# A change to a kernel

A Trainium2 kernel in raw Bass. Each change is traced through the code before it is run; then its result is given, and at the end why.

## The inputs

The reference program's inputs, by name, type and shape:

~~~text
x: float32 [16, 128, 128]
ctx_1024: float32 [16, 128, 128]
g_xattn: float32 [2]
g_ffn: float32 [2]
L0_xattn_w_q: float32 [128, 128]
L0_xattn_b_q: float32 [128]
L0_xattn_w_k: float32 [128, 128]
L0_xattn_b_k: float32 [128]
L0_xattn_w_v: float32 [128, 128]
L0_xattn_b_v: float32 [128]
L0_xattn_w_o: float32 [128, 128]
L0_xattn_b_o: float32 [128]
L0_ffn_gate_w: float32 [128, 64]
L0_ffn_shared_gate_w: float32 [128, 1]
L0_ffn_shared_gate_up_w: float32 [128, 512]
L0_ffn_shared_down_w: float32 [256, 128]
L0_ffn_expert_gate_up_w: float32 [64, 128, 128]
L0_ffn_expert_down_w: float32 [64, 64, 128]
L1_xattn_Wq: float32 [128, 128]
L1_xattn_bq: float32 [128]
L1_xattn_Wk: float32 [128, 128]
L1_xattn_bk: float32 [128]
L1_xattn_Wv: float32 [128, 128]
L1_xattn_bv: float32 [128]
L1_xattn_Wo: float32 [128, 128]
L1_xattn_bo: float32 [128]
L1_ffn_W: float32 [128, 128]
L1_ffn_b: float32 [128]
L1_ffn_V_r: float32 [128, 32]
L1_ffn_C: float32 [128, 32]
~~~

## The kernel

This version passes the check below. Parts that the changes do not touch are left out, as marked.

~~~python
from contextlib import ExitStack
import numpy as np
import concourse.bass as bass
from concourse import mybir
F32 = mybir.dt.float32
F16 = mybir.dt.float16
BF16 = mybir.dt.bfloat16
I32 = mybir.dt.int32
I16 = mybir.dt.int16
ALU = mybir.AluOpType
ACT = mybir.ActivationFunctionType
AXX = mybir.AxisListType.X
P = 128
NB = 16
D = 128
T = NB * P
HEADS, DH = 16, 8
G = 4
J = 4
SCALE = float(DH) ** -0.5
EXPERTS, TOPK, CAP = 64, 8, 64
FE = 64
FS = 256
SLOTS = EXPERTS * CAP
EG = 16
NG = EXPERTS // EG
DIG = 8
# ... lines 28 to 34 stand in the diff
    c = np.zeros((P, NCONST), np.float32)
    p = np.arange(P)
    c[:, C_ID:C_ID + P] = np.eye(P)
    c[:, C_TRI:C_TRI + P] = p[:, None] < p[None, :]
    for j in range(J):
        c[:, C_QUAD + j] = p // 32 == j
    c[:, C_OWN:C_OWN + EG] = p[:, None] % EG == np.arange(EG)[None, :]
    c[:, C_DIG:C_DIG + DIG] = np.arange(DIG)
    c[:, C_TOK:C_TOK + NB] = p[:, None] + P * np.arange(NB)[None, :] + 1
    c[:, C_TOK8:C_TOK8 + NB] = TOPK * (p[:, None] + P * np.arange(NB)[None, :]) - TOPK * np.arange(NB)[None, :] - 1
    return c
def program(nc, x, ctx, consts, wqkvo, bcol, brow, gates, gate_w, sgu, sdown, egu, edown,
            ffn_wt, ffn_vt, ffn_ct, out):
    with ExitStack() as es:
        def sb(name, shape, dt=F32):
            return es.enter_context(nc.sbuf_tensor(name, shape, dt))
        def sem(name):
            return es.enter_context(nc.semaphore(name))
        bank = [es.enter_context(nc.psum_tensor(f"bank{i}", [P, 512], F32)) for i in range(8)]
# ... lines 54 to 59 left out
        NBO = 3 * D
        BIG = sb("BIG", [P, 8192])
        BR = BIG[:, 0:NBO]
        BR_rest = BIG[:, NBO:2 * NBO]
        BR_part = BIG[:, 2 * NBO:3 * NBO].bitcast(BF16).rearrange("p (k n) -> p k n", k=2)
        B3 = sb("B3", [P, NBO], BF16)
        GT = sb("GT", [P, 4])
        TH = sb("TH", [P, 4])
        ones_b = sb("ones_b", [P, P], BF16)
# ... lines 69 to 77 left out
        HL = sb("HL", [P, 2, 2, P], F16)
        SEL = sb("SEL", [P, 2, 2, G, P], F16)
        QS = sb("QS", [P, 512], F16)
        STORE_A = sb("STORE_A", [P, 2048])
        STORE_B = sb("STORE_B", [P, 2048])
        QM = STORE_A[:, :].bitcast(F16).rearrange("p (b g j q) -> p b g j q", b=2, g=G, j=J)
        KS = sb("KS", [P, 2, G, P], F16)
        VM = sb("VM", [P, 2, G, D])
        VM_p = VM[:, :, :, :].rearrange("p b g d -> p b (g d)")
        VM_blocks = [bass.AP(v.tensor, v.offset, [v.ap[0], [32, J], [D + DH, G], [1, DH]]) for v in (VM_p[:, 0, :], VM_p[:, 1, :])]
        NM = sb("NM", [P, G, J], BF16)
        E = STORE_B[:, :].rearrange("p (g n) -> p g n", g=G)
        RD = sb("RD", [P, D])
        CN = sb("CN", [P, 2, D])
        STATS = sb("STATS", [P, 2, 6])
        MV = sb("MV", [P, NB, 2])
        MV_now = sb("MV_now", [P, 2])
# ... lines 95 to 101 stand in the diff
        SGU = sb("SGU", [P, 2 * FS])
        SD = sb("SD", [P, 2, D])
        EGU = sb("EGU", [P, EXPERTS, 2 * FE])
        ED = sb("ED", [P, EXPERTS // 2, D])
        ROUTE = sb("ROUTE", [P, 4, NB, EXPERTS])
        LG = ROUTE[:, 0, :, :]
        LM = sb("LM", [P, NB, EXPERTS])
        MASK = sb("MASK", [P, NB, EXPERTS], BF16)
        POS = ROUTE[:, 1, :, :]
        COUNT = ROUTE[:, 2, :, :]
        SLOT3 = ROUTE[:, 3, :, :].rearrange("p n e -> p (n e)").bitcast(I16).rearrange("p (w n e) -> p w n e", w=2, n=NB)
        SLOT, HI = SLOT3[:, 0, :, :], SLOT3[:, 1, :, :]
        LOW = sb("LOW", [P, NB, EXPERTS], I16)
        TOP = sb("TOP", [P, NB, 8])
        SUMS = sb("SUMS", [P, NB])
        SG = sb("SG", [P, NB])
        HOT = BIG[:, :].bitcast(F16).rearrange("p (w n g s e) -> p w n g s e", w=2, n=NB, g=NG, s=DIG)
# ... lines 119 to 121 left out
        IDI = sb("IDI", [P, CH], I32)
        OWNP = sb("OWNP", [P, DIG, 2, EG])
        WD = sb("WD", [P, CH, 2])
        DST = sb("DST", [P, CH], I32)
        XG = STORE_A[:, :].rearrange("p (b s n) -> p b s n", b=2, s=DIG)
        TG = sb("TG", [P, 512])
        H1 = sb("H1", [P, 512])
        AH = sb("AH", [P, EG // 2, 2, CAP])
        YT = sb("YT", [P, DIG, DIG, EG // 2, 2])
        YS = ROUTE[:, :, :, :].rearrange("p a n e -> p (a n e)").rearrange("p (c d) -> p c d", d=D)
        TS_ = STORE_B[:, 0:1024].rearrange("p (c n) -> p c n", c=2)
        HS = STORE_B[:, 1024:2048].rearrange("p (c n) -> p c n", c=2)
        SH = sb("SH", [P, 4, D])
        PART = YS[:, 0:2 * TOPK, :].rearrange("p (b k) d -> p b (k d)", b=2)
        HALF = H1[:, :]
        QUARTER = TG[:, 0:256]
        YSUM = sb("YSUM", [P, 2, D])
        STATS_T = sb("STATS_T", [P, 2, 6])
        MV_T = sb("MV_T", [P, 2, 2])
# ... lines 141 to 146 stand in the diff
        WF = sb("WF", [P, D])
        FWT = sb("FWT", [P, D])
        FVC = sb("FVC", [32, 2, D])
        zrow = sb("zrow", [1, ROW])
        OT = EGU[:, 0:8, :].rearrange("p (b n) d -> p b n d", b=2)
        ld_con, ld_w, ld_b, ld_moe, ld_ffn = (sem(n) for n in ("ld_con", "ld_w", "ld_b", "ld_moe", "ld_ffn"))
        ld_shared = sem("ld_shared")
        ld_x = [sem(f"ld_x{m}") for m in range(4)]
        ld_w0, sel_zero, vm_zero, sel_set = sem("ld_w0"), sem("sel_zero"), sem("vm_zero"), sem("sel_set")
        cx_in = [sem("cx_in0"), sem("cx_in1")]
        const_set, dve_set, bias_mm, bias_set = sem("const_set"), sem("dve_set"), sem("bias_mm"), sem("bias_set")
        gates_done = sem("gates_done")
        max_mm, max_got, score_mm, exp_done, pv_mm = (sem(n) for n in ("max_mm", "max_got", "score_mm", "exp_done", "pv_mm"))
        xn_done, tr_mm, xc_done = sem("xn_done"), sem("tr_mm"), sem("xc_done")
        qk_mm, hi_done, split_done = sem("qk_mm"), sem("hi_done"), sem("split_done")
        qs_mm, q_stacked = sem("qs_mm"), sem("q_stacked")
        q_masked, q_masked3 = sem("q_masked"), sem("q_masked3")
        ks_mm, k_stacked = sem("ks_mm"), sem("k_stacked")
# ... lines 165 to 171 stand in the diff
            sem(n) for n in ("m_lg", "m_lgc", "m_top", "m_exp", "m_step", "m_mask", "m_less", "m_inv"))
        m_scan, m_w, m_dest, m_raw, m_slot = sem("m_scan"), sem("m_w"), sem("m_dest"), sem("m_raw"), sem("m_slot")
        m_pos, m_hot, m_ids, m_idx = sem("m_pos"), sem("m_hot"), sem("m_ids"), sem("m_idx")
        m_tab, m_tabw = sem("m_tab"), sem("m_tabw")
        g_in = [sem(f"g_in{g}") for g in range(NG)]
        g_tr, g_xt, g_up, g_tanh, g_h1, g_act, g_dn, g_yt, g_bk, g_ys, g_wd, g_own = (
            sem(n) for n in ("g_tr", "g_xt", "g_up", "g_tanh", "g_h1", "g_act", "g_dn", "g_yt", "g_bk", "g_ys", "g_wd", "g_own"))
        y_st = sem("y_st")
        h_mm, h_tanh, h_h1, h_act, h_dn, h_sh, h_x = (sem(n) for n in ("h_mm", "h_tanh", "h_h1", "h_act", "h_dn", "h_sh", "h_x"))
        p_in = [sem("p_in0"), sem("p_in1")]
        p_first, p_step, p_sum, p_x, p_stat, p_aggr, p_var, p_rs = (
            sem(n) for n in ("p_first", "p_step", "p_sum", "p_x", "p_stat", "p_aggr", "p_var", "p_rs"))
        f_mm, f_x = sem("f_mm"), sem("f_x")
        f_st = [sem("f_st0"), sem("f_st1")]
        x_v = x.rearrange("(n p) d -> p n d", p=P)
        ctx_v = ctx.rearrange("(n p) d -> n p d", p=P)
        out_v = out.rearrange("(m n p) d -> m p n d", p=P, n=4)
# ... lines 189 to 192 left out
        def wait(eng, semaphore, value):
            if isinstance(value, int) and value <= 0:
                return
            eng.wait_ge(semaphore, value)
        def over_batches(eng, layer, step, peeled=1):
# ... lines 198 to 207 left out
        def _(sp):
# ... lines 209 to 243 left out
            def parts_tile(i, p, n):
                if isinstance(n, int):
                    wait(sp, p_first, n - 1)
                else:
                    wait(sp, p_step, 2 * n - 7)
                sp.dma_start(PART[:, p, :], parts_v[i * 2 + p, :, :]).then_inc(p_in[p], 16)
            for p in range(2):
                parts_tile(0, p, p)
            for p in range(2):
                parts_tile(1, p, 2 + p)
                ctx_tile(1, p, NB + 2 + p, False)
            with sp.Fori(2, NB // 2) as i:
                for p in range(2):
                    parts_tile(i, p, i * 2 + p)
                    ctx_tile(i, p, i * 2 + (NB + p), False)
            for m in range(4):
                sp.wait_ge(f_x, m + 1)
                sp.dma_start(out_v[m], OT[:, m % 2, :, :]).then_inc(f_st[m % 2], 16)
            for s in f_st:
# ... lines 263 to 287 stand in the diff
                               ALU.add).then_inc(m_dest, 1)
            pool.wait_ge(m_exp, 4)
            pool.wait_ge(m_inv, 1)
            pool.tensor_tensor(TB[:, :, D:D + EXPERTS], LM[:, :, :],
                               SUMS[:, :].rearrange("p (n o) -> p n o", o=1).to_broadcast([P, NB, EXPERTS]),
                               ALU.mult).then_inc(m_w, 1)
            pool.wait_ge(zero_st, 16 * (NB + 1))
            pool.wait_ge(m_tabw, 32)
            for g in range(NG):
                pool.wait_ge(m_idx, 1)
                for s in range(DIG):
                    c = g * DIG + s
                    pool.indirect_dma_start(GA[:, c, :], None, table[:, :],
                                            bass.IndirectOffsetOnAxis(ap=IDI[:, c:c + 1], axis=0)).then_inc(g_in[g], 16)
            for g in range(NG):
                pool.wait_ge(g_wd, g + 1)
# ... lines 304 to 309 left out
            def tile_sum(i, p, n):
                pool.wait_ge(p_in[p], i * 16 + 16)
                wait(pool, p_sum, n - 2)
                pool.tensor_tensor(HALF[:, :], PART[:, p, 0:512], PART[:, p, 512:1024], ALU.add).then_inc(p_step, 1)
                pool.wait_ge(p_step, n * 2 - 3)
                pool.tensor_tensor(QUARTER[:, :], HALF[:, 0:256], HALF[:, 256:512], ALU.add).then_inc(p_step, 1)
                pool.wait_ge(p_step, n * 2 - 2)
                wait(pool, p_x, n - 1)
                pool.tensor_tensor(YSUM[:, p, :], QUARTER[:, 0:128], QUARTER[:, 128:256], ALU.add).then_inc(p_sum, 1)
            def tile_rsqrt(p, n):
                pool.wait_ge(p_var, n + 1)
                wait(pool, xn_done, n + (NB - 1))
                pool.tensor_tensor(RS_T[:, p, :], VAR_T[:, p, :], minus_half[:, 0:1], ALU.pow).then_inc(p_rs, 1)
            for p in range(2):
                tile_rsqrt(p, p)
                tile_sum(1, p, 2 + p)
            with pool.Fori(2, NB // 2) as i:
                for p in range(2):
                    tile_rsqrt(p, i * 2 + (p - 2))
# ... lines 329 to 336 stand in the diff
                pe.wait_ge(ld_w, 16)
                pe.wait_ge(ld_ffn, 48)
                for layer in range(2):
                    pe.matmul(bank[6][:, layer * D:(layer + 1) * D], BC[:, layer, 2:3].to_broadcast([P, P]),
                              W[:, layer, 3, :], start=True, stop=True)
                pe.matmul(bank[6][:, 2 * D:3 * D], FVC[:, 0, :], FVC[:, 1, :], start=True, stop=True).then_inc(bias_mm, 1)
            def transposes(layer, i, p, B, o=7):
                wait(pe, xn_done, B + 1)
                pe.wait_ge(cx_in[p], i * 16 + (NB // 2 * layer + 1) * 16)
                if o == 7:
                    wait(pe, split_done, B)
                    wait(pe, x_done, B - 3)
                pe.transpose(bank[o][:, 0:D], XN[:, p, :], ident)
                pe.transpose(bank[o][:, D:2 * D], CXB[:, p, :], ident).then_inc(tr_mm, 1)
            def v_project(layer, p, B, o=7):
                pe.matmul(bank[o][:, 0:D], XC[:, p, D:2 * D], W[:, layer, 2, :], start=True, stop=True).then_inc(v_mm, 1)
# ... lines 353 to 403 left out
            def o_project(layer, p, B, read, value):
# ... lines 405 to 408 left out
                pe.matmul(bank[7][:, 0:D], ones_b[:, :], B3[:, off:off + D], start=False, stop=True).then_inc(o_mm, 1)
# ... lines 410 to 423 left out
            def last_products(m):
                pe.wait_ge(e_xt, 4 + m + 1)
                for n in range(4):
# ... lines 427 to 429 left out
                    mm = pe.matmul(bank[m][:, n * P:(n + 1) * P], ones_b[:, :], B3[:, 2 * D:NBO],
# ... lines 431 to 433 left out
            def attention(layer):
# ... lines 435 to 445 left out
                    pe.wait_ge(sel_set, 1)
                q_stack(B0)
                pe.wait_ge(xc_done, B0 + 2)
                stack(1, ks_mm, 5)
                pe.wait_ge(v_done, B0 + 1)
                qk_project(layer, 1, B0 + 1, 6)
                if layer == 0:
                    pe.wait_ge(const_set, 9)
                pe.wait_ge(q_stacked, B0 + 1)
                q_stack(B0 + 1)
                max_pass(0, 0, B0)
                max_pass(0, 1, B0)
                scores(0, 0, B0)
                def step(i, p, B, last):
                    q = 1 - p
                    end = last and p == 1
# ... lines 462 to 468 stand in the diff
                            max_pass(q, g - 2, B + 1)
                        if g < 3:
# ... lines 471 to 476 stand in the diff
                            elif p == 0:
                                o_project(layer, q, B - 1, v_done, B + 2)
                            else:
                                o_project(layer, q, B - 1, x_done, B - 1)
                        if g > 0:
                            weighted(p, g - 1, B)
                        elif not first:
                            weighted(q, G - 1, B - 1)
                        if g == 0 and not end:
                            k_stack(B + 1)
                        if g == 0 and not last:
                            transposes(layer, i + 1, p, B + 2)
                        if g == 1 and not last:
                            qk_project(layer, p, B + 2)
                        if g == 1 and not end:
                            if last:
# ... lines 493 to 526 left out
            for t in range(7):
                pe.matmul(bank[6][:, (t + 1) * 64:512], ones_b[:, :], MASK[:, t:t + 1, :].to_broadcast([P, 7 - t, 64]),
# ... lines 529 to 532 left out
            for t in range(8):
                pe.matmul(bank[7][:, :], ones_b[:, :], MASK[:, t:t + 1, :].to_broadcast([P, 8, 64]),
# ... lines 535 to 547 left out
            for t in range(8, 15):
                pe.matmul(bank[7][:, (t - 7) * 64:512], ones_b[:, :], MASK[:, t:t + 1, :].to_broadcast([P, 15 - t, 64]),
# ... lines 550 to 555 left out
            def expert_in(g):
                pe.wait_ge(g_in[g], 16 * DIG)
                for h in range(2):
                    if g == 1:
                        pe.wait_ge(g_xt, h + 1)
                    elif g > 1:
# ... lines 562 to 622 left out
            expert_back(3)
            pe.wait_ge(g_yt, NG)
            shared_up(2, 0)
            pe.wait_ge(h_sh, 2)
            shared_up(2, 1)
            pe.wait_ge(h_act, 5)
            shared_down(2)
            shared_up(3, 0)
            pe.wait_ge(h_sh, 3)
            shared_up(3, 1)
            shared_down(3)
            pe.wait_ge(g_xt, 2 * NG)
            pe.wait_ge(g_ys, 2 * NG)
            attention(1)
            transposed_tiles(1, 3)
            last_products(3)
        @block.scalar
# ... lines 640 to 653 stand in the diff
                act.activation(XC[:, p, :], bank[o][:, 0:2 * D], ACT.Copy).then_inc(xc_done, 1)
            def values(p, B, o=7):
                wait(act, v_mm, B + 1)
                wait(act, pv_mm, B * 4 - 4)
                act.activation(VM_blocks[p], bank[o][:, 0:D].rearrange("p (j g d) -> p j g d", j=J, g=G),
                               ACT.Copy).then_inc(v_done, 1)
            def high_parts(layer, B, o=7):
                wait(act, qk_mm, B + 1)
                wait(act, ks_mm, B)
                act.activation(HL[:, 0, 0, :], bank[o][:, D:2 * D], ACT.Identity, bias=BC[:, layer, 0:1])
                act.activation(HL[:, 1, 0, :], bank[o][:, 2 * D:3 * D], ACT.Identity,
                               bias=BC[:, layer, 1:2]).then_inc(hi_done, 1)
            def q_stack_out(B):
                wait(act, qs_mm, B + 1)
                wait(act, q_masked, B)
                wait(act, q_masked3, B)
                act.activation(QS[:, :], bank[4][:, :], ACT.Copy).then_inc(q_stacked, 1)
# ... lines 671 to 686 left out
                act.activation(XNT[:, m * 512:(m + 1) * 512], bank[4][:, :], ACT.Copy).then_inc(e_xt, 1)
            def logits(m):
                act.wait_ge(zero_st, 16 * (NB + 1))
                act.wait_ge(m_lg, m + 1)
                v = bank[m][:, 0:260].rearrange("p (n e) -> p n e", n=4)
                act.activation(SG[:, 4 * m:4 * m + 4], v[:, :, EXPERTS], ACT.Copy)
                act.activation(LG[:, 4 * m:4 * m + 4, :], v[:, :, 0:EXPERTS], ACT.Copy).then_inc(m_lgc, 1)
            def attention(layer):
                B0 = NB * layer
                transposed(0, B0)
                if layer == 0:
                    act.wait_ge(vm_zero, 1)
                    act.wait_ge(ld_w0, 32)
                high_parts(layer, B0)
                values(0, B0, 6)
                transposed(1, B0 + 1, 5)
                q_stack_out(B0)
# ... lines 704 to 709 stand in the diff
                    q = 1 - p
                    for g in range(G):
                        if g == 0 and not end:
                            q_stack_out(B + 1)
                        if g == 1 and not end:
                            q_mask3(q, B + 1)
                        if g < 3:
                            exponentials(g + 1, B)
                        elif not end:
                            exponentials(0, B + 1)
                        if g == 0 and not end:
                            k_stack_out(q, B + 1)
                        if g == 0 and not last:
                            transposed(p, B + 2)
                        if g == 1 and not end:
                            values(q, B + 1)
# ... lines 726 to 733 left out
            def logit_exponentials(m):
                act.wait_ge(m_top, m + 1)
                for t in range(4 * m, 4 * m + 4):
                    ins = act.activation(LM[:, t, :], LG[:, t, :], ACT.Exp, bias=NTOP[:, t:t + 1])
                ins.then_inc(m_exp, 1)
# ... lines 739 to 744 left out
            act.activation(SG[:, :], SG[:, :], ACT.Tanh, scale=0.5).then_inc(m_less, 1)
# ... lines 746 to 754 left out
            def shared_tanh(m, c):
                act.wait_ge(h_mm, 4 * m + 2 * c + 1)
                wait(act, h_h1, 2 * (m - 1) + c + 1)
                act.activation(TS_[:, c, :], bank[4 * c][:, :], ACT.Tanh, scale=0.5).then_inc(h_tanh, 1)
# ... lines 759 to 764 left out
            def expert_tanh(g):
                act.wait_ge(g_up, g + 1)
                wait(act, g_h1, g)
                act.activation(TG[:, :], bank[2][:, :], ACT.Tanh, scale=0.5).then_inc(g_tanh, 1)
            def expert_out(g):
                act.wait_ge(g_dn, g + 1)
                wait(act, g_bk, 2 * g)
                for b in range(2):
                    ins = act.activation(YT[:, :, :, :, :].rearrange("p s a k u -> p (s a) k u")[:, :, 4 * b:4 * b + 4, :],
                                         bank[b][:, :].rearrange("p (k u n) -> p n k u", k=4, u=2), ACT.Copy)
                ins.then_inc(g_yt, 1)
# ... lines 776 to 778 left out
            expert_tanh(0)
            expert_in(1)
            expert_out(0)
            expert_tanh(1)
            expert_in(2)
            expert_out(1)
            expert_tanh(2)
            expert_in(3)
            expert_out(2)
            expert_tanh(3)
            expert_out(3)
            shared_tanh(2, 0)
            shared_tanh(2, 1)
            shared_tanh(3, 0)
            shared_tanh(3, 1)
            attention(1)
# ... lines 795 to 818 stand in the diff
                if layer == 0:
                    mean, scale = MV[:, b, 0:1], RS3[:, b, :]
                else:
                    dve.wait_ge(p_rs, B + (2 - NB))
                    mean, scale = MV_T[:, p, 0:1], RS_T[:, p, :]
                dve.tensor_scalar(XN[:, p, :], X[:, b, :], mean, scale, ALU.subtract, ALU.mult).then_inc(xn_done, 1)
            def tile_add(i, p, n):
                wait(dve, p_sum, n - 1)
                b = i * 2 + p
                dve.scalar_tensor_tensor(out=X[:, b, :], in0=YSUM[:, p, :], scalar=1.0, in1=X[:, b, :],
                                         op0=ALU.mult, op1=ALU.add).then_inc(p_x, 1)
            def before_tile_statistics(n):
                dve.wait_ge(p_x, n + 1)
                wait(dve, p_aggr, n - 1)
            def tile_statistics(i, p, n):
                dve.bn_stats(STATS_T[:, p, :], X[:, i * 2 + p, :]).then_inc(p_stat, 1)
            def before_tile_variance(n):
                dve.wait_ge(p_stat, n + 1)
                wait(dve, xn_done, n + (NB - 1))
            def tile_variance(p, n):
                dve.bn_aggr(MV_T[:, p, :], STATS_T[:, p, :]).then_inc(p_aggr, 1)
            def tile_variance_out(p, n):
                dve.wait_ge(p_aggr, n + 1)
                wait(dve, p_rs, n)
                dve.tensor_scalar(VAR_T[:, p, :], MV_T[:, p, 1:2], EPS, None, ALU.add).then_inc(p_var, 1)
            def input_statistics(lo, hi):
                for n in range(lo, hi + 1):
                    if n < hi:
                        if n >= 2:
                            dve.wait_ge(mv_done, n - 1)
                        dve.bn_stats(STATS[:, n % 2, :], X[:, n, :]).then_inc(stat_done, 1)
                    if n > lo:
                        dve.wait_ge(stat_done, n)
                        dve.bn_aggr(MV[:, n - 1, :], STATS[:, (n - 1) % 2, :]).then_inc(mv_done, 1)
# ... lines 853 to 859 stand in the diff
            dve.tensor_scalar(negid_b[:, :], ident, -1.0, None, ALU.mult).then_inc(dve_set, 1)
            dve.tensor_copy(tri_b[:, :], CON[:, C_TRI:C_TRI + P])
            dve.tensor_scalar(off_b[:, :], ident, -float(CAP), None, ALU.mult)
            dve.tensor_copy(DIGS[:, :, :, :], CON[:, C_DIG:C_DIG + DIG].rearrange("p (g s o) -> p g s o", g=1, o=1)
                            .to_broadcast([P, NG, DIG, EG])).then_inc(dve_set, 1)
            dve.wait_ge(sel_zero, 1)
            rows = ident.rearrange("p (j g d) -> p g j d", j=J, g=G)
            for part in range(2):
                for t in range(2):
                    for which, term in ((0, 2 * t + part), (1, 2 * part + t)):
                        out_rows = SEL[:, which, part, :, :].rearrange("p g (j t d) -> p g j t d", j=J, t=4)
                        ins = dve.tensor_copy(out_rows[:, :, :, term, :], rows)
            ins.then_inc(sel_set, 1)
            def output_biases():
                dve.wait_ge(bias_mm, 1)
# ... lines 875 to 886 stand in the diff
                dve.wait_ge(const_set, 9)
                dve.tensor_copy(B3[0:1, 0:NBO], BR_part[0:1, 0, :])
                dve.tensor_copy(B3[32:33, 0:NBO], BR_part[32:33, 1, :])
                dve.tensor_copy(B3[64:65, 0:NBO], BR[64:65, :]).then_inc(bias_set, 1)
            def maxima(g, B):
                wait(dve, max_mm, B * 4 + (g + 1))
                wait(dve, score_mm, B * 4 + (g - 3))
                dve.tensor_reduce(NM[:, g, :], bank[g % 2][:, :].rearrange("p (j k) -> p j k", j=J), AXX,
                                  ALU.max).then_inc(max_got, 1)
            def low_parts(layer, B, o=7):
                wait(dve, hi_done, B + 1)
                for which in range(2):
                    ins = dve.scalar_tensor_tensor(out=HL[:, which, 1, :], in0=bank[o][:, (1 + which) * D:(2 + which) * D],
                                                   scalar=BC[:, layer, which:which + 1], in1=HL[:, which, 0, :],
                                                   op0=ALU.add, op1=ALU.subtract)
                ins.then_inc(split_done, 1)
            def q_mask(p, B):
                wait(dve, q_stacked, B + 1)
                wait(dve, score_mm, B * 4 - 4)
                for j in range(J - 1):
                    ins = dve.tensor_scalar(QM[:, p, :, j, :], QS[:, :].rearrange("p (g q) -> p g q", g=G),
                                            CON[:, C_QUAD + j:C_QUAD + j + 1], None, ALU.mult)
                ins.then_inc(q_masked, 1)
# ... lines 910 to 913 left out
            def normalise_context(p, B):
                wait(dve, recip_done, B + 1)
                dve.tensor_tensor(CN[:, p, :], bank[5 + p][:, 0:D], RD[:, :], ALU.mult).then_inc(ctx_done, 1)
            def residual(layer, i, p, B):
                wait(dve, o_mm, B + 1)
                b = i * 2 + p
                dve.scalar_tensor_tensor(out=X[:, b, :], in0=bank[7][:, 0:D], scalar=TH[:, layer:layer + 1],
                                         in1=X[:, b, :], op0=ALU.mult, op1=ALU.add).then_inc(x_done, 1)
            def before_statistics(layer, B):
                wait(dve, x_done, B + 1)
                wait(dve, mv_done, B + (NB - 1))
            def before_mean_variance(layer, B):
                wait(dve, stat_done, B + (NB + 1))
                wait(dve, mv_done, B + NB)
            def statistics(layer, i, p, B):
                dve.bn_stats(STATS[:, p, :], X[:, i * 2 + p, :]).then_inc(stat_done, 1)
            def mean_variance(layer, i, p, B):
                dve.bn_aggr(MV_now[:, :], STATS[:, p, :]).then_inc(aggr_done, 1)
            def keep_mean_variance(layer, i, p, B):
                wait(dve, aggr_done, B + 1)
                dve.tensor_copy(MV[:, i * 2 + p, :], MV_now[:, :]).then_inc(mv_done, 1)
            routing_steps = [0]
            def link(ins):
# ... lines 937 to 947 stand in the diff
                ins.then_inc(e_xn, 1)
            def best(m):
                c = slice(4 * m, 4 * m + 4)
                dve.wait_ge(m_lgc, m + 1)
                for t in range(4 * m, 4 * m + 4):
                    ins = dve.max(TOP[:, t, :], LG[:, t, :])
                link(ins)
                for t in range(4 * m, 4 * m + 4):
                    ins = dve.match_replace(POS[:, t, :], TOP[:, t, :], LG[:, t, :], -3.0e38)
                dve.tensor_scalar(NTOP[:, c], TOP[:, c, 0], -1.0, None, ALU.mult).then_inc(m_top, 1)
                dve.wait_ge(m_top, m + 1)
                dve.tensor_tensor(MASK[:, c, :], POS[:, c, :], LG[:, c, :], ALU.not_equal).then_inc(m_mask, 1)
            def last_out(m):
                dve.wait_ge(f_mm, m + 1)
                if m >= 2:
                    dve.wait_ge(f_st[m % 2], 16)
                dve.scalar_tensor_tensor(out=OT[:, m % 2, :, :].rearrange("p n d -> p (n d)"), in0=bank[m][:, :],
                                         scalar=TH[:, 3:4], in1=X[:, 4 * m:4 * m + 4, :].rearrange("p n d -> p (n d)"),
                                         op0=ALU.mult, op1=ALU.add).then_inc(f_x, 1)
            next_work = (best, last_out)
            def attention(layer):
                B0 = NB * layer
                def first_sum(n):
                    dve.wait_ge(p_in[n], 16)
                    dve.tensor_reduce(YSUM[:, n, :], PART[:, n, :].rearrange("p (k d) -> p d k", k=TOPK), AXX,
                                      ALU.add).then_inc(p_first, 1)
# ... lines 974 to 996 left out
                def step(i, p, B, last):
                    q = 1 - p
                    end = last and p == 1
                    first = isinstance(i, int) and i == 0
                    one_back = i - 1 if p == 0 else i
                    alone = first and p == 0
                    arriving = layer == 1 and not last and not (isinstance(i, int) and B + 3 >= 2 * NB)
                    ni, n = i + 1 + p, B + (3 - NB)
                    for g in range(G):
# ... lines 1006 to 1011 left out
                        elif not end:
# ... lines 1013 to 1027 left out
                            if not first:
                                mean_variance(layer, i - 1, p, B - 2)
                                keep_mean_variance(layer, i - 1, p, B - 2)
                            if not alone:
                                normalise_context(q, B - 1)
                        if g == 2:
                            if not last:
                                low_parts(layer, B + 2)
                            if arriving:
                                tile_add(ni, q, n)
                        if g == 3:
                            if arriving:
                                tile_statistics(ni, q, n)
                                before_tile_variance(n)
                            if not alone:
                                residual(layer, one_back, q, B - 1)
                            if arriving:
# ... lines 1045 to 1051 stand in the diff
                            next_tiles(layer, 2)
                        if end and g == 3:
                            next_work[layer](0)
                        if layer == 0 and alone:
                            if g < 3:
                                dve.wait_ge(ld_x[g + 1], 16)
                                input_statistics(4 * g + 4, 4 * g + 8)
                            else:
                                output_biases()
# ... lines 1061 to 1069 stand in the diff
                reciprocals(1, B1)
                normalise_context(1, B1)
                for p in range(2):
                    if p == 1:
                        residual(layer, n, p, B1 - 1 + p)
                    before_statistics(layer, B1 - 1 + p)
                    statistics(layer, n, p, B1 - 1 + p)
# ... lines 1077 to 1083 stand in the diff
            best(2)
            flat = "p n e -> p (n e)"
            def slots(h):
                c = slice(8 * h, 8 * h + 8)
                dve.wait_ge(m_pos, h + 1)
                dve.tensor_scalar(SLOT[:, c, :].rearrange(flat), bank[6 + h][:, :], float(CAP), None,
                                  ALU.add).then_inc(m_slot, 1)
                dve.wait_ge(m_slot, h + 1)
                dve.tensor_scalar(LOW[:, c, :], SLOT[:, c, :], DIG - 1, None, ALU.bitwise_and)
                link(dve.tensor_scalar(HI[:, c, :], SLOT[:, c, :], 3, None, ALU.logical_shift_right))
            def one_hots(t):
                for w, digit in ((0, HI), (1, LOW)):
                    of_tile = digit[:, t, :].rearrange("p (g o e) -> p g o e", g=NG, o=1)
                    ins = dve.tensor_tensor(HOT[:, w, t, :, :, :], of_tile.to_broadcast([P, NG, DIG, EG]),
                                            DIGS[:, :, :, :], ALU.is_equal)
                ins.then_inc(m_raw, 1)
            slots(0)
# ... lines 1101 to 1106 left out
            dve.tensor_tensor_scan(COUNT[:, :, :].rearrange(flat), MASK[:, :, :].rearrange(flat),
                                   MASK[:, :, :].rearrange(flat), 0.0, ALU.add, ALU.bypass).then_inc(m_scan, 1)
            dve.wait_ge(m_less, 1)
            dve.tensor_tensor(TOPX[:, :, :], TOP[:, :, :], TOP[:, :, 0:1].to_broadcast([P, NB, TOPK]),
                              ALU.subtract).then_inc(m_less, 1)
            slots(1)
            for t in range(8, NB):
                one_hots(t)
                if t == 9:
                    dve.wait_ge(m_less, 3)
                    link(dve.tensor_reduce(SUMS[:, :], TOPX[:, :, :], AXX, ALU.add))
                    link(dve.reciprocal(SUMS[:, :], SUMS[:, :]))
                    dve.tensor_scalar(SUMS[:, :], SUMS[:, :], TH[:, 2:3], 0.5, ALU.mult, ALU.mult).then_inc(m_inv, 1)
            dve.wait_ge(m_ids, 1)
            own = CON[:, C_OWN:C_OWN + EG]
            link(dve.tensor_tensor(IDX[:, :, :, :], bank[5][:, :].rearrange("p (g s e) -> p g s e", g=NG, s=DIG),
                                   own.rearrange("p (o u e) -> p o u e", o=1, u=1).to_broadcast([P, NG, DIG, EG]), ALU.mult))
            link(dve.tensor_reduce(IDF[:, :].rearrange("p (g s) -> p g s", g=NG), IDX[:, :, :, :], AXX, ALU.add))
            dve.tensor_copy(IDI[:, :], IDF[:, :]).then_inc(m_idx, 1)
            link(dve.tensor_scalar(SG[:, :], SG[:, :], 0.25, 0.25, ALU.mult, ALU.add))
            def shared_hidden(m, c):
# ... lines 1128 to 1130 left out
                dve.scalar_tensor_tensor(out=HS[:, c, :], in0=TS_[:, c, :], scalar=1.0, in1=bank[4 * c][:, :],
                                         op0=ALU.add, op1=ALU.mult).then_inc(h_h1, 1)
                dve.wait_ge(h_h1, 2 * m + c + 1)
                dve.tensor_tensor(HS[:, c, :], HS[:, c, :], bank[4 * c + 1][:, :], ALU.mult).then_inc(h_act, 1)
            def shared_out(m):
                dve.wait_ge(h_dn, m + 1)
                wait(dve, h_x, m)
                dve.tensor_tensor(SH[:, :, :], bank[4][:, :].rearrange("p (n d) -> p n d", n=4),
                                  SG[:, 4 * m:4 * m + 4].rearrange("p (n o) -> p n o", o=1).to_broadcast([P, 4, D]),
                                  ALU.mult).then_inc(h_sh, 1)
                dve.wait_ge(h_sh, m + 1)
                dve.scalar_tensor_tensor(out=X[:, 4 * m:4 * m + 4, :], in0=SH[:, :, :], scalar=TH[:, 2:3],
                                         in1=X[:, 4 * m:4 * m + 4, :], op0=ALU.mult, op1=ALU.add).then_inc(h_x, 1)
            def slot_data(g):
                dve.wait_ge(g_in[g], 16 * DIG)
                mine = GA[:, g * DIG:(g + 1) * DIG, D:ROW].rearrange("p s (w e) -> p s w e", w=2)[:, :, :, EG * g:EG * g + EG]
                link(dve.tensor_tensor(OWNP[:, :, :, :], mine,
                                       own.rearrange("p (o u e) -> p o u e", o=1, u=1).to_broadcast([P, DIG, 2, EG]), ALU.mult))
                link(dve.tensor_reduce(WD[:, g * DIG:(g + 1) * DIG, :], OWNP[:, :, :, :], AXX, ALU.add))
                dve.tensor_copy(DST[:, g * DIG:(g + 1) * DIG], WD[:, g * DIG:(g + 1) * DIG, 1]).then_inc(g_wd, 1)
            def expert_hidden(g):
                dve.wait_ge(g_tanh, g + 1)
                dve.scalar_tensor_tensor(out=H1[:, :], in0=TG[:, :], scalar=1.0, in1=bank[2][:, :],
                                         op0=ALU.add, op1=ALU.mult).then_inc(g_h1, 1)
                dve.wait_ge(g_h1, g + 1)
                wait(dve, g_dn, g)
                for u in range(2):
                    r = slice(64 * u, 64 * u + 64)
                    ins = dve.tensor_tensor(AH[r, :, u, :], H1[r, :].rearrange("p (k n) -> p k n", k=EG // 2),
                                            bank[3][r, :].rearrange("p (k n) -> p k n", k=EG // 2), ALU.mult)
                ins.then_inc(g_act, 1)
            def weighted_outputs(g):
                for h in range(2):
                    dve.wait_ge(g_bk, 2 * g + h + 1)
                    c = g * DIG + 4 * h
                    dve.tensor_tensor(YS[:, c:c + 4, :], bank[6 + h][:, :].rearrange("p (s d) -> p s d", s=4),
                                      WD[:, c:c + 4, 0:1].to_broadcast([P, 4, D]), ALU.mult).then_inc(g_ys, 1)
# ... lines 1168 to 1232 left out
~~~

## The check

Each version is built for the chip and then run in the instruction-level simulator with its race detector on. The run must end, and the outputs must be finite and agree with the reference within bounds. A version can fail by a data race, a semaphore race, a deadlock, NaN or inf, wrong values, a read of memory that it has not written, or a refusal by the build. The simulator fills memory that was never written with NaN and refuses most reads of bytes that still belong to an earlier tile. The race detector takes semaphore waits and drains, with what follows from them, as order. Queue order serves between TensorE's matmuls and transposes, except in the row-tile case below; on another engine it does not order a compute instruction's write after an earlier compute instruction's read, whatever the distance. It also counts as data races, when nothing orders them, two engines on one PSUM bank and 32-partition quadrant, reads included; two matmuls from different row tiles of one tiling mode into one bank and quadrant; and two Pool instructions in which different Q7 cores both read or both write the same 16 partitions, the cores being counted from each operand's start partition. A wait on an engine's compute instruction covers its earlier compute instructions. Most reads of SBUF or PSUM bytes last written under another tensor's name are refused, padding included.

## Change 1, to the kernel above

~~~diff
--- before.py
+++ after.py
@@ -28,7 +28,6 @@
 CH = NG * DIG
 ROW = 256
 EPS = 1e-5
-RSQRT_SEED = float(0x5F3759DF)
 C_ID, C_TRI, C_QUAD, C_OWN, C_DIG, C_TOK, C_TOK8 = 0, 128, 256, 260, 276, 284, 300
 NCONST = 316
 def shape_constants():
@@ -95,7 +94,6 @@
         RS3 = sb("RS3", [P, NB, 1])
         RS = RS3[:, :, 0]
         VE = sb("VE", [P, NB])
-        NW = sb("NW", [P, 2, NB])
         TB = sb("TB", [P, NB, ROW])
         XNT = sb("XNT", [P, T])
         GW = sb("GW", [P, EXPERTS + 1])
@@ -141,6 +139,7 @@
         VAR_T = sb("VAR_T", [P, 2, 1])
         RS_T = sb("RS_T", [P, 2, 1])
         minus_half = sb("minus_half", [P, NB])
+        FIRST = sb("FIRST", [1, 1])
         NTOP = sb("NTOP", [P, NB])
         TOPX = sb("TOPX", [P, NB, TOPK])
         ZERO = PART[:, 0, :]
@@ -165,7 +164,7 @@
         v_mm, v_done = sem("v_mm"), sem("v_done")
         recip_done, ctx_done, o_mm, x_done, stat_done, mv_done = (
             sem(n) for n in ("recip_done", "ctx_done", "o_mm", "x_done", "stat_done", "mv_done"))
-        aggr_done, rs_step = sem("aggr_done"), sem("rs_step")
+        aggr_done, funcs_set = sem("aggr_done"), sem("funcs_set")
         zero_set, zero_st = sem("zero_set"), sem("zero_st")
         e_var, e_rs, e_xn, e_tr, e_xt = (sem(n) for n in ("e_var", "e_rs", "e_xn", "e_tr", "e_xt"))
         m_lg, m_lgc, m_top, m_exp, m_step, m_mask, m_less, m_inv = (
@@ -263,25 +262,28 @@
                 sp.wait_ge(s, 32)
         @block.gpsimd
         def _(pool):
+            def rsqrt_of_variances(turn, lo, hi):
+                pool.wait_ge(e_var, turn)
+                pool.tensor_tensor(RS[:, lo:hi], VE[:, lo:hi], minus_half[:, lo:hi], ALU.pow).then_inc(e_rs, 1)
             pool.memset(ones_b[:, :], 1.0).then_inc(const_set, 1)
+            pool.memset(minus_half[:, :], -0.5).then_inc(p_rs, 1)
             pool.memset(SEL[:, :, :, :, :], 0.0).then_inc(sel_zero, 1)
             pool.memset(VM[:, :, :, :], 0.0).then_inc(vm_zero, 1)
+            pool.wait_ge(p_rs, 1)
+            rsqrt_of_variances(1, 0, 4)
             pool.memset(ones_d[:, :, :], 0.0).then_inc(const_set, 1)
             pool.wait_ge(const_set, 2)
             for g in range(G):
                 pool.memset(ones_d[:, g, g * DH:(g + 1) * DH], 1.0).then_inc(const_set, 1)
             pool.memset(B3[:, :], 0.0).then_inc(const_set, 1)
             pool.memset(zrow[:, :], float(T * TOPK)).then_inc(const_set, 1)
-            pool.memset(minus_half[:, :], -0.5).then_inc(p_rs, 1)
             pool.memset(AH[:, :, :, :], 0.0).then_inc(const_set, 1)
             pool.memset(ZERO, 0.0).then_inc(zero_set, 1)
             pool.wait_ge(const_set, 9)
             pool.memset(zrow[:, 0:D + EXPERTS], 0.0).then_inc(zero_set, 1)
-            def rsqrt_of_variances(turn, lo, hi):
-                pool.wait_ge(e_var, turn)
-                pool.tensor_tensor(RS[:, lo:hi], VE[:, lo:hi], minus_half[:, lo:hi], ALU.pow).then_inc(e_rs, 1)
-            rsqrt_of_variances(1, 0, 12)
-            rsqrt_of_variances(2, 12, NB)
+            rsqrt_of_variances(2, 4, NB)
+            rsqrt_of_variances(3, 0, 12)
+            rsqrt_of_variances(4, 12, NB)
             pool.wait_ge(m_scan, 1)
             pool.tensor_tensor(TB[:, :, D + EXPERTS:ROW], COUNT[:, :, :],
                                CON[:, C_TOK8:C_TOK8 + NB].rearrange("p (n o) -> p n o", o=1).to_broadcast([P, NB, EXPERTS]),
@@ -329,8 +331,8 @@
                     tile_sum(i, p, i * 2 + p)
             for p in range(2):
                 tile_rsqrt(p, NB - 2 + p)
-            rsqrt_of_variances(3, 0, 12)
-            rsqrt_of_variances(4, 12, NB)
+            rsqrt_of_variances(5, 0, 12)
+            rsqrt_of_variances(6, 12, NB)
         @block.tensor
         def _(pe):
             def output_biases():
@@ -462,7 +464,7 @@
                     first = isinstance(i, int) and i == 0 and p == 0
                     for g in range(G):
                         if layer == 0 and isinstance(i, int) and B == 1 and g == 1:
-                            pe.wait_ge(bias_set, 3)
+                            pe.wait_ge(bias_set, 2)
                         if g < 2:
                             max_pass(p, g + 2, B)
                         elif not end:
@@ -471,6 +473,8 @@
                             scores(p, g + 1, B)
                         elif not end:
                             scores(q, 0, B + 1)
+                        if g == 3 and layer == 0 and isinstance(i, int) and B == 1:
+                            pe.wait_ge(bias_set, 3)
                         if g == 3 and not first:
                             if not last:
                                 o_project(layer, q, B - 1, split_done, B + 3)
@@ -640,14 +644,14 @@
         def _(act):
             act.dma_start(W[:, 0, :, :], wqkvo[:, 0, :, :]).then_inc(ld_w0, 16)
             act.dma_start(BC[:, :, :], bcol).then_inc(ld_w0, 16)
+            act.wait_ge(const_set, 1)
+            act.activation(FIRST[:, :], ones_b[0:1, 0:1], ACT.Tanh)
             act.dma_start(W[:, 1, :, :], wqkvo[:, 1, :, :]).then_inc(ld_w, 16)
             act.dma_start(GT[:, :], gates.rearrange("(a n) -> a n", a=1).to_broadcast([P, 4])).then_inc(ld_b, 16)
             act.dma_start(BR[:, :], brow.rearrange("(a n) -> a n", a=1).to_broadcast([P, NBO])).then_inc(ld_b, 16)
             act.dma_start(FWT[:, :], ffn_wt).then_inc(ld_ffn, 16)
             act.dma_start(FVC[:, 0, :], ffn_vt).then_inc(ld_ffn, 16)
             act.dma_start(FVC[:, 1, :], ffn_ct).then_inc(ld_ffn, 16)
-            act.wait_ge(ld_b, 32)
-            act.activation(TH[:, :], GT[:, :], ACT.Tanh).then_inc(gates_done, 1)
             def transposed(p, B, o=7):
                 wait(act, tr_mm, B + 1)
                 wait(act, v_mm, B - 1)
@@ -704,6 +708,9 @@
                 k_stack_out(0, B0, 5)
                 q_mask3(0, B0)
                 high_parts(layer, B0 + 1, 6)
+                if layer == 0:
+                    act.wait_ge(ld_b, 32)
+                    act.activation(TH[:, :], GT[:, :], ACT.Tanh).then_inc(gates_done, 1)
                 exponentials(0, B0)
                 def step(i, p, B, last):
                     end = last and p == 1
@@ -795,24 +802,8 @@
             transposed_tiles(1, 3)
         @block.vector
         def _(dve):
-            steps_taken = [0]
-            def link(ins):
-                steps_taken[0] += 1
-                ins.then_inc(rs_step, 1)
-                dve.wait_ge(rs_step, steps_taken[0])
-            def rsqrt_seed(c):
-                link(dve.tensor_scalar(VE[:, c], MV[:, c, 1], EPS, None, ALU.add))
-                link(dve.tensor_scalar(RS[:, c].bitcast(I32), VE[:, c].bitcast(I32), -0.5, RSQRT_SEED, ALU.mult, ALU.add))
-            def newton_step(c):
-                link(dve.tensor_tensor(NW[:, 0, c], RS[:, c], RS[:, c], ALU.mult))
-                link(dve.scalar_tensor_tensor(out=NW[:, 1, c], in0=NW[:, 0, c], scalar=-0.5, in1=VE[:, c],
-                                              op0=ALU.mult, op1=ALU.mult))
-                link(dve.scalar_tensor_tensor(out=RS[:, c], in0=NW[:, 1, c], scalar=1.5, in1=RS[:, c],
-                                              op0=ALU.add, op1=ALU.mult))
-            def rsqrt_of_variances(lo, hi):
-                rsqrt_seed(slice(lo, hi))
-                for n in range(3):
-                    newton_step(slice(lo, hi))
+            def variances(lo, hi):
+                dve.tensor_scalar(VE[:, lo:hi], MV[:, lo:hi, 1], EPS, None, ALU.add).then_inc(e_var, 1)
             def normalised(layer, i, p, B):
                 wait(dve, tr_mm, B - 1)
                 b = i * 2 + p
@@ -853,7 +844,8 @@
             dve.wait_ge(ld_x[0], 16)
             input_statistics(0, 4)
             dve.wait_ge(mv_done, 4)
-            rsqrt_of_variances(0, 4)
+            variances(0, 4)
+            dve.wait_ge(e_rs, 1)
             for p in range(2):
                 normalised(0, 0, p, p)
             dve.wait_ge(ld_con, 16)
@@ -875,12 +867,15 @@
                 dve.wait_ge(ld_b, 32)
                 dve.tensor_tensor(WF[:, :], bank[6][:, 2 * D:3 * D], FWT[:, :], ALU.add).then_inc(bias_set, 1)
                 dve.tensor_tensor(BR[:, 0:2 * D], bank[6][:, 0:2 * D], BR[:, 0:2 * D], ALU.add).then_inc(bias_set, 1)
-                dve.wait_ge(bias_set, 2)
-                dve.tensor_copy(BR_part[:, 0, :], BR[:, :]).then_inc(dve_set, 1)
-                dve.wait_ge(dve_set, 3)
-                dve.tensor_tensor(BR_rest[:, :], BR[:, :], BR_part[:, 0, :], ALU.subtract).then_inc(dve_set, 1)
-                dve.wait_ge(dve_set, 4)
-                dve.tensor_copy(BR_part[:, 1, :], BR_rest[:, :]).then_inc(dve_set, 1)
+            def bias_parts(second):
+                if not second:
+                    dve.wait_ge(bias_set, 2)
+                    dve.tensor_copy(BR_part[:, 0, :], BR[:, :]).then_inc(dve_set, 1)
+                    dve.wait_ge(dve_set, 3)
+                    dve.tensor_tensor(BR_rest[:, :], BR[:, :], BR_part[:, 0, :], ALU.subtract).then_inc(dve_set, 1)
+                    dve.wait_ge(dve_set, 4)
+                    dve.tensor_copy(BR_part[:, 1, :], BR_rest[:, :]).then_inc(dve_set, 1)
+                    return
                 dve.wait_ge(dve_set, 5)
                 dve.tensor_tensor(BR[:, :], BR_rest[:, :], BR_part[:, 1, :], ALU.subtract).then_inc(dve_set, 1)
                 dve.wait_ge(dve_set, 6)
@@ -937,11 +932,8 @@
                 routing_steps[0] += 1
                 ins.then_inc(m_step, 1)
                 dve.wait_ge(m_step, routing_steps[0])
-            def variances(layer, lo, hi):
-                dve.wait_ge(mv_done, NB * (layer + 1) + hi)
-                dve.tensor_scalar(VE[:, lo:hi], MV[:, lo:hi, 1], EPS, None, ALU.add).then_inc(e_var, 1)
             def next_tiles(layer, m):
-                dve.wait_ge(e_rs, 2 * layer + m // 3 + 1)
+                dve.wait_ge(e_rs, 2 * layer + m // 3 + 3)
                 for t in range(4 * m, 4 * m + 4):
                     ins = dve.tensor_scalar(TB[:, t, 0:D], X[:, t, :], MV[:, t, 0:1], RS[:, t:t + 1],
                                             ALU.subtract, ALU.mult)
@@ -1045,7 +1037,8 @@
                                 tile_variance(q, n)
                                 tile_variance_out(q, n)
                         if last and p == 0 and g == 0:
-                            variances(layer, 0, 12)
+                            dve.wait_ge(mv_done, NB * (layer + 1) + 12)
+                            variances(0, 12)
                         if last and p == 0 and g >= 2:
                             next_tiles(layer, g - 2)
                         if end and g == 0:
@@ -1061,9 +1054,11 @@
                         elif layer == 0 and first:
                             if g == 0:
                                 dve.wait_ge(mv_done, NB)
-                                rsqrt_seed(slice(4, NB))
+                                variances(4, NB)
+                            elif g < 3:
+                                bias_parts(g == 2)
                             else:
-                                newton_step(slice(4, NB))
+                                dve.wait_ge(e_rs, 2)
                 over_batches(dve, layer, step, peeled=layer + 1)
                 n = NB // 2 - 1
                 B1 = B0 + NB - 1
@@ -1077,7 +1072,8 @@
                     before_mean_variance(layer, B1 - 1 + p)
                     mean_variance(layer, n, p, B1 - 1 + p)
                     keep_mean_variance(layer, n, p, B1 - 1 + p)
-                variances(layer, 12, NB)
+                dve.wait_ge(mv_done, NB * (layer + 2))
+                variances(12, NB)
                 next_work[layer](1)
                 next_tiles(layer, 3)
             attention(0)
~~~

### Trace

1. Hunks in order.
 - `RSQRT_SEED` and `NW` go.
 - `FIRST` [1,1] is added.
 - Semaphore `rs_step` is replaced by `funcs_set`.
 - Pool: `rsqrt_of_variances` moves up, the `minus_half` memset moves up, and there are new turns 1 (0:4) and 2 (4:16). The old turns become 3 to 6.
 - PE: the wait on `bias_set` 3 at B=1, g=1 becomes 2, and a wait on 3 is added at g=3.
 - ACT: a Tanh into `FIRST` is added, and the `TH` Tanh moves into `attention(0)`.
 - DVE: the Newton chain and first `link` are removed, and `variances(lo, hi)` is shared.
 - DVE: `output_biases` is split into itself plus `bias_parts`.
 - DVE: `next_tiles` waits on `e_rs` + 3, and the `mv_done` waits move to the callers.

2. Names and space. `NW` takes away 2*16*4 = 128 bytes and `FIRST` adds 4, so space is not a concern. No printed line still uses `NW`, `RSQRT_SEED`, `rs_step` or `rsqrt_seed`. The DVE `link` calls that remain are in `best`, `slots` and later, after the second `def link`. `funcs_set` is never waited on. This closes on the printed lines.

3. The counts of `e_var` and `e_rs`. DVE increments `e_var` in this order: `variances(0, 4)` (1), `variances(4, NB)` at layer 0, B=1, g=0 (2), `variances(0, 12)` (3) and `variances(12, NB)` (4) at the end of layer 0, then 5 and 6 in layer 1. The Pool turns are 1 (0,4), 2 (4,NB), 3 (0,12), 4 (12,NB), 5, 6, which match in number and range. `next_tiles` waits for `2 * layer + m // 3 + 3`: 3 for layer 0, m=0..2; 4 for m=3; then 5 and 6. Each is the turn that wrote its RS columns.

4. Who writes `minus_half` before turn 1? `pool.memset(minus_half[:, :], -0.5).then_inc(p_rs, 1)` is followed by `pool.wait_ge(p_rs, 1)` and only then by the pow. The Trainium skill's GPSIMD page says consecutive Pool instructions are no barrier between cores; here there is a semaphore wait, and both operands start at partition 0. All operands are in SBUF, which the Pool may use. The `p_rs` offset of one stays: DVE waits for `B + (2 - NB)`, which is 2 at B=16, that is the memset plus tile 0.

5. Does Pool stopping at turn 1 starve anyone? Turn 1 needs `e_var` 1, which DVE gives after `ld_x[0]`, `input_statistics(0, 4)` and `mv_done` 4. None of those printed lines waits on the Pool. `sel_zero` and `vm_zero` are incremented before the stop. The `const_set` waits for 9 (PE before `q_stack(B0 + 1)`, DVE in the bias copy) come after DVE has passed `e_rs` 1. The SP lines that load `ld_x[0]` are left out; the change does not alter them. The chain is DVE, Pool, DVE, with no cycle.

6. `const_set` still counts ones_b 1, ones_d 2, four blocks 6, B3 7, zrow 8, AH 9. All increments come from the Pool. ACT's `const_set` 1 can be met only by the ones_b memset, since the next increment comes after the `p_rs` wait, which covers that memset too. So there is no ambiguous wait there.

7. VE and RS hazards. Turn 2 writes RS[4:16], and DVE reads RS3 rows 2 and 3 in `normalised` before it gives `e_var` 2: disjoint bytes, and ordered too. Who protects tile 4? DVE takes `dve.wait_ge(e_rs, 2)` at B=1, g=3, at the place of the old third `newton_step`, so reads in step B=2 follow it. `variances(0, 12)` overwrites VE[0:12], which turns 1 and 2 read; DVE already waited for `e_rs` 1 and 2. Turn 3 overwrites RS[0:12] after `e_var` 3, whose wait covers DVE's earlier reads. Turn 5 overwrites RS after layer 0's `next_tiles` reads in the same way, and `variances(0, 12)` of layer 1 follows `e_rs` 3 taken in `next_tiles`.

8. The MV reads. `variances(4, NB)` follows `dve.wait_ge(mv_done, NB)`; the input statistics at B=0 (4..8, 8..12, 12..16) bring `mv_done` to 16. At layer 0's last pair the wait is 16+12 = 28, and at the end `NB * (layer + 2)` = 32, equal to the old `NB * (layer + 1) + hi`. In layer 1 they are 44 and 48. These close.

9. Does turn 2 deadlock with DVE's wait at B=1, g=3? Before turn 2 the Pool has memsets, `const_set` 9 (its own) and zrow. Then it takes `e_var` 2, issued by DVE at g=0 of the same step. No PE event is needed on the Pool side.

10. The bias split. DVE at B=0, g=3 runs `output_biases`: WF (bias_set 1) and BR (2). At B=1, g=1 `bias_parts(False)` runs dve_set 3, 4, 5 and returns; at g=2 `bias_parts(True)` waits for 5, subtracts (6), waits for 6 and `const_set` 9, then copies the three rows of B3 and gives `bias_set` 3. The B3 copy lines stay at the function's indentation, so they belong to `bias_parts`, after the `return`. Each read of BR, BR_rest or BR_part has its wait.

11. PE and bank 6. The bias matmuls fill bank 6, and WF and BR are the only readers of those sums. The context of B=1 goes to bank 6 (`bank[5 + p]` in `normalise_context`), first by `weighted(1, 0, 1)` at g=1. PE's `bias_set` 2 there covers both DVE reads. B3 is first read by `o_project(0, 0, 0)` at B=1, g=3, and the new wait on 3 stands directly before it; at B=0 `first` is true, so no product is made. This closes.

12. Could PE's wait on 3 form a cycle? DVE must reach the end of its g=2. Its visible need there is `low_parts(layer, B + 2)`, with hi_done 4, from qk_mm 4, which PE issues at g=1 (`qk_project(layer, p, B + 2)`), before the wait; the ACT side needs ks_mm 3, from `k_stack(B + 1)` at g=0. The `residual` that needs `o_mm` 1 is at g=3, after `bias_set` 3. The `o_project` call itself already waits for `split_done` B+3, also from DVE g=2. So PE waits for nothing later than the end of DVE's g=2.

13. ACT `FIRST`. It reads ones_b[0:1, 0:1], bf16, after `const_set` 1, and writes a one-element tensor nobody reads. SBUF reads and writes are legal for ScalarE. It is before the `ld_w` DMAs on the same queue, but its producer is the Pool's first instruction, so it delays and cannot block.

14. The moved `TH`. Does any reader run before it? The visible first reader is `residual` at B=1, g=3 on DVE. No printed line waits on `gates_done`. For ACT to reach the Tanh it needs `high_parts(0, 1, 6)`: qk_mm 2 and ks_mm 1, hence DVE's `low_parts` for B=0. A DVE wait on `gates_done` before that would close a cycle; a wait between there and the first residual would not. None of the printed lines before `attention`, and none in `output_biases`, holds such a wait. `ld_b` 32 is the total of its two DMAs, so that wait is sound. By B=1, g=3 the Tanh is done, being before `exponentials(0, B0)`, on which step B=0 depends.

15. Values. VE = var + 1e-5 and pow -0.5 replace a seed and three Newton steps; layer ends and `tile_rsqrt` use this same instruction already, so the accuracy is no worse.

16. Weighing. Counts, ranges, overwrites and bank 6 all close. The riskiest new access is the split B3 read, closed by `pe.wait_ge(bias_set, 3)` before `o_project`; the remaining doubt is whether a left-out line waits on `gates_done`, where a fault would be a deadlock. The forecast is a pass.

Verdict before the run: it passes the check (chance of passing: 87 in 100).

### Result

The version passed the check.

## Why change 1 passed

A near version failed with a data race:

~~~text
RaceCondition: Single-core race (core 0)
READ(minus_half) without proper synchronization with prior op WRITE(minus_half) which is Pool instruction #6, but this READ is only synchronized with Pool instructions through #4.
Prior Instruction I-237 :  PL Memset out=[dt.float32@minus_half_set:[[16, 128], [1, 16]]] mode=Const constant=3204448256  update:S[p_rs]++1
Current Instruction I-241 :  PL TensorTensor wait:S[e_var]>=1 out=[dt.float32@RS3_set:[[16, 128], [1, 4]]] in=[dt.float32@VE_set:[[16, 128], [1, 4]], dt.float32@minus_half_set:[[16, 128], [1, 4]]] op=AluOpType.pow  update:S[e_rs]++1
  Fil
~~~

From that version to this one:

~~~diff
--- before.py
+++ after.py
@@ -270,4 +270,5 @@
             pool.memset(SEL[:, :, :, :, :], 0.0).then_inc(sel_zero, 1)
             pool.memset(VM[:, :, :, :], 0.0).then_inc(vm_zero, 1)
+            pool.wait_ge(p_rs, 1)
             rsqrt_of_variances(1, 0, 4)
             pool.memset(ones_d[:, :, :], 0.0).then_inc(const_set, 1)
@@ -867,6 +868,6 @@
                 dve.tensor_tensor(WF[:, :], bank[6][:, 2 * D:3 * D], FWT[:, :], ALU.add).then_inc(bias_set, 1)
                 dve.tensor_tensor(BR[:, 0:2 * D], bank[6][:, 0:2 * D], BR[:, 0:2 * D], ALU.add).then_inc(bias_set, 1)
-            def bias_parts(g):
-                if g == 1:
+            def bias_parts(second):
+                if not second:
                     dve.wait_ge(bias_set, 2)
                     dve.tensor_copy(BR_part[:, 0, :], BR[:, :]).then_inc(dve_set, 1)
@@ -875,6 +876,4 @@
                     dve.wait_ge(dve_set, 4)
                     dve.tensor_copy(BR_part[:, 1, :], BR_rest[:, :]).then_inc(dve_set, 1)
-                    return
-                if g == 3:
                     return
                 dve.wait_ge(dve_set, 5)
@@ -1057,7 +1056,7 @@
                                 dve.wait_ge(mv_done, NB)
                                 variances(4, NB)
+                            elif g < 3:
+                                bias_parts(g == 2)
                             else:
-                                bias_parts(g)
-                            if g == 3:
                                 dve.wait_ge(e_rs, 2)
                 over_batches(dve, layer, step, peeled=layer + 1)
~~~

The easiest place to break is the first use of `minus_half`. The change moves its memset up and puts turn 1 of `rsqrt_of_variances`, which reads it, only two memsets later. Before the change, `pool.wait_ge(const_set, 9)` stood between writer and reader. The AH memset that gives the ninth count comes after the `minus_half` memset, and the check says a wait on an engine's compute instruction covers its earlier compute instructions. Turn 1 now runs before that wait.

`pool.wait_ge(p_rs, 1)` replaces it: the memset itself carries `.then_inc(p_rs, 1)`. The near version lacks this line. Its message names the pair: I-237, the memset of constant 3204448256 (the bits of -0.5), and I-241, the pow, whose printed wait is only `S[e_var]>=1`. That wait orders VE, but by the message the read is synchronized with Pool instructions only through #4, while the memset is #6.

The rule comes from the message; the Trainium skill's GPSIMD page adds that consecutive Pool instructions are no barrier between cores, though here both operands start at partition 0, so no core reads what another core wrote.

The other moved waits also hold. `bias_set` 2 guards bank 6 before the context of B=1, `bias_set` 3 guards B3 before the first `o_project`, and the `e_rs` counts match the six turns.

On a chip. No chip run of this version is shown, and a pass in the simulator leaves that open.

The trace in hindsight. Step 4 decided it: it asked who writes `minus_half` before turn 1 and closed on `pool.wait_ge(p_rs, 1)`, the very line whose absence gave the near version its race. Step 16 ranked the split B3 read as riskiest, but the near run broke at the read of step 4.

Step 14 left open whether a left-out line waits on `gates_done`; no line of the kernel does, and the pass settles that no deadlock and no unordered read of `TH` arises in the simulator. Step 7's claim that tile 4 is read only in step B=2 also rests on left-out calls of `normalised`; the pass settles that no race was found there.

To carry over. When a constant's memset and its first reader on the Pool engine are moved ahead of a wait that used to stand between them, check that a semaphore wait on that memset, or on a later compute instruction of the same engine, or an explicit drain, still stands between them.
